# A change to a kernel

A Trainium2 kernel in raw Bass. Each change is traced through the code before it is run; then its result is given, and at the end why.

## The inputs

From the reference program:

~~~python
kernel_name = 'mk_perceiver_d2_seqx_r4_64f019'
~~~

The reference program's inputs, by name, type and shape:

~~~text
x: float32 [16, 64, 256]
ctx_1024: float32 [16, 256, 256]
mask_BxS2_ik0: int32 [16, 256]
L0_xattn_ln_l_w: float32 [256]
L0_xattn_ln_l_b: float32 [256]
L0_xattn_ln_c_w: float32 [256]
L0_xattn_ln_c_b: float32 [256]
L0_xattn_Wq: float32 [256, 1024]
L0_xattn_Wkv: float32 [256, 2048]
L0_xattn_Wo: float32 [1024, 256]
L0_xattn_bo: float32 [256]
L0_attn_wq: float32 [256, 64]
L0_attn_bq: float32 [64]
L0_attn_wqc: float32 [64, 128]
L0_attn_bqc: float32 [128]
L0_attn_wqr: float32 [256, 128]
L0_attn_bqr: float32 [128]
L0_attn_wkv: float32 [256, 64]
L0_attn_bkv: float32 [64]
L0_attn_wkr: float32 [256, 128]
L0_attn_bkr: float32 [128]
L0_attn_wkc: float32 [64, 128]
L0_attn_bkc: float32 [128]
L0_attn_wv: float32 [64, 256]
L0_attn_bv: float32 [256]
L0_attn_wo: float32 [256, 256]
L0_attn_bo: float32 [256]
L0_ffn_ln1_g: float32 [256]
L0_ffn_ln1_b: float32 [256]
L0_ffn_ln2_g: float32 [256]
L0_ffn_ln2_b: float32 [256]
L0_ffn_Wq: float32 [256, 256]
L0_ffn_Wk: float32 [256, 256]
L0_ffn_Wv: float32 [256, 256]
L0_ffn_Wo: float32 [256, 256]
L0_ffn_Wg: float32 [256, 8]
L0_ffn_W1: float32 [8, 256, 1024]
L0_ffn_b1: float32 [8, 1024]
L0_ffn_W2: float32 [8, 1024, 256]
L0_ffn_b2: float32 [8, 256]
L1_xattn_Wq: float32 [256, 256]
L1_xattn_bq: float32 [256]
L1_xattn_Wk: float32 [256, 256]
L1_xattn_bk: float32 [256]
L1_xattn_Wv: float32 [256, 256]
L1_xattn_bv: float32 [256]
L1_xattn_Wo: float32 [256, 256]
L1_xattn_bo: float32 [256]
L1_attn_W_Q: float32 [256, 256]
L1_attn_W_K: float32 [256, 256]
L1_attn_W_V: float32 [256, 256]
L1_attn_W_O: float32 [256, 256]
L1_ffn_k0: bool [512, 1024]
L1_ffn_k1: bool [1024, 1024]
L1_ffn_k2: bool [1024, 256]
L1_ffn_s0: float32 []
L1_ffn_s1: float32 []
L1_ffn_s2: float32 []
~~~

## The kernel

This version passes the check below. Parts that the changes do not touch are left out, as marked.

~~~python
from contextlib import ExitStack
import numpy as np
import concourse.bass as bass
from concourse import mybir
F32 = mybir.dt.float32
F32R = mybir.dt.float32r
BF16 = mybir.dt.bfloat16
U8 = mybir.dt.uint8
U32 = mybir.dt.uint32
I32 = mybir.dt.int32
ALU = mybir.AluOpType
ACT = mybir.ActivationFunctionType
AX_X = mybir.AxisListType.X
P = 128
B, N, D, S = 16, 64, 256, 256
T = B * N // P
KD = D // P
H = 16
INNER = 1024
VW = 66
XVW = 18
# ... lines 22 to 36 left out
def build(nc, a, out):
    with ExitStack() as ctx:
# ... lines 39 to 47 left out
        ps = ctx.enter_context(nc.psum_tensor("ps", [P, 8, 512], F32))
# ... lines 49 to 117 left out
        before = sb("before", [P, P], BF16)
        ones = sb("ones", [P, P], BF16)
# ... lines 120 to 124 left out
        class X0:
            cin = sb("x0cin", [P, 2, 4, D])
            cn = sb("x0cn", [P, 4, D])
            lat = sb("x0lat", [P, D])
# ... lines 129 to 135 left out
            v = sb("x0v", [P, 4, H, VW])
# ... lines 137 to 150 left out
        class SB:
            hT = sb("sa_hT", [P, KD, P])
# ... lines 153 to 156 left out
            v = [sb(f"sa_v{i}", [P, H, XVW]) for i in range(3)]
# ... lines 158 to 161 left out
            rinv = sb("sa_rinv", [P, H])
# ... lines 163 to 202 left out
        class X1:
# ... lines 204 to 209 left out
            v = [sb(f"x1v{i}", [P, 4, H, XVW]) for i in range(2)]
# ... lines 211 to 213 left out
            rinv = sb("x1rinv", [P, H])
# ... lines 215 to 267 left out
        ROW_BASE = {k: i * T for i, k in enumerate(("mla", "ffn", "moe", "x1", "attn", "mlp"))}
        LEAD = 5
        ITEMS = [("mla", _t) for _t in range(LEAD)]
        for _t in range(LEAD, T):
            ITEMS += [("ffn", _t - LEAD), ("mla", _t)]
        LAST_MLA = len(ITEMS) - 1
        ITEMS += [("ffn", _t) for _t in range(T - LEAD, T)] + [("attn", _t) for _t in range(T)]
        SPANS = ((0, 2 * T), (2 * T, 3 * T))
        NEXT = {"mla": "ffn", "ffn": "moe", "attn": "mlp"}
        def is_mla(n):
            return 0 <= n < len(ITEMS) and ITEMS[n][0] == "mla"
        def mla_pair(n):
            return is_mla(n) and is_mla(n + 1)
        def is_ffn(n):
            return 0 <= n < len(ITEMS) and ITEMS[n][0] == "ffn"
        def routed(span, n):
            return span == 0 and n < 2 * T and is_ffn(n)
        ROWS = {(k, _t): n * T + _t for k, n in (("mla", 0), ("mlp", 5)) for _t in range(T)}
# ... lines 286 to 292 stand in the diff
        for _n in range(-2, 2 * T + 2):
            _order += [_n + 3] * (_n + 3 < 2 * T) + [("moe", _n - 2)] * (is_ffn(_n - 2) and _n - 2 < 2 * T)
        ROW_APPLIED = {k: i + 1 for i, k in enumerate(_order)}
        ROW_APPLIED.update({2 * T + _t: 4 * T + _t + 1 for _t in range(T)})
        def row_statistics(dve, src, s, idx):
            dve.wait_ge(rn_rstd, idx + 1)
            dve.sem_inc(dve_go, 1)
            nc.vector.bn_stats(rn_st[:, s, :], src).then_inc(rn_stats, 1)
# ... lines 301 to 327 left out
        class Ring:
            def __init__(self, banks, fills, by_dve, fill, by_act_sem, by_dve_sem, more_by_dve=()):
                self.banks, self.fills, self.fill = banks, fills, fill
# ... lines 331 to 338 left out
            def wait_emptied(self, eng, t, k):
                eng.wait_ge(*self.emptied[self.at[t, k]])
            def wait_filled(self, eng, t, k):
                eng.wait_ge(self.fill, self.at[t, k] + 1)
            def wait_free(self, pe, t, k):
                n = self.at[t, k] - len(self.banks)
                if n >= 0:
                    pe.wait_ge(*self.emptied[n])
        class SA:
            fill = sem("sa_fill")
# ... lines 349 to 361 left out
            exp = sem("sa_exp")
# ... lines 363 to 365 left out
        class C0:
            fill, by_act, by_dve = SA.fill, SA.by_act, SA.by_dve
# ... lines 368 to 372 left out
            ones = sem("c0_ones")
            scores = sem("c0_scores")
            exp = sem("c0_exp")
            clip = sem("c0_clip")
            pv = sem("c0_pv")
# ... lines 378 to 381 left out
        FILLS = [(("x0", 0), k) for k in ("cT0", "cT1", "lat", "q0", "q1") + tuple(f"K{i}" for i in range(4)) + tuple(f"A{g}{par}" for g in range(4) for par in range(2))]
        for t in range(T):
            nxt = t + 1 < T
            FILLS += [(("x0", t), f"v{i}") for i in range(2 * (t > 0), 4)]
            FILLS += [(("x0", t + 1), k) for k in ("cT0", "cT1", "lat") if nxt]
            FILLS += [(("x0", t), f"v{i}") for i in range(4, 8)]
            if nxt:
                FILLS += [(("x0", t + 1), k) for k in ("q0", "q1", "A00", "A01")] + [(("x0", t), "T0")]
                FILLS += [(("x0", t + 1), k) for k in ("A10", "A11", "v0", "A20", "A21")] + [(("x0", t), "T1")]
                FILLS += [(("x0", t + 1), k) for k in ("v1", "A30", "A31")] + [(("x0", t), "y")]
            else:
# ... lines 393 to 406 stand in the diff
            for _n in range(_lo - (0 if _lo else 1), _hi + (1 if _lo else 4)):
                def _at(m, *kinds):
                    return [(m, k) for k in kinds if _lo <= m < _hi]
                def _routed(m, k):
                    return [(m, k)] if routed(_lo, m) else []
                FILLS += _at(_n, "neg")
                FILLS += _at(_n + 2, *(("lat", "rope", "qkc") if is_mla(_n + 2) else ("k", "q"))) + _at(_n - 1, "pv")
                _early = mla_pair(_n + 2)
                FILLS += _routed(_n - 3, "router") + _at(_n + 2, "v") + _at(_n + 3, "hT") * _early + _at(_n - 1, "T", "y")
                FILLS += _at(_n + 3, "hT") * (not _early) + _routed(_n - 2, "mT") + _routed(_n - 3, "rank")
        _more = [(n, "v") for n, (k, _) in enumerate(ITEMS) if k == "mla"] + [(n, k) for n, k in FILLS if k[0] == "A"]
        _more += [(("x1", t), k) for t in range(T) for k in ("cT0", "q", "k1")]
        RS = Ring([ps[:, i, :] for i in range(4)], FILLS, ("cT1", "q1", "K1", "K3", "v1", "v3", "v5", "v7", "T1", "rope", "k", "pv", "y", "router", "rank"),
                  SA.fill, SA.by_act, SA.by_dve, _more)
# ... lines 421 to 423 left out
        def wait_emptied(eng, t, k):
            RS.wait_emptied(eng, ("x0", t), k)
# ... lines 426 to 429 left out
        S_BANK, PV_BANK = (4, 5), 6
        def pe_x0(pe):
            g = X0
            def fill_cT(t, i):
# ... lines 434 to 439 left out
                last.then_inc(C0.fill, 1)
            def fill_lat(t):
                wait_bank(pe, t, "lat")
                dst = bank_of(t, "lat")
                for i in range(KD):
                    last = nc.tensor.transpose(dst[:, i * P:i * P + P], g.lat[:, i * P:i * P + P], ident)
                last.then_inc(C0.fill, 1)
            def fill_q(t, i):
                if i == 0:
                    if t == 0:
                        pe.wait_ge(ld["x0q"], 16)
                    wait_emptied(pe, t, "lat")
# ... lines 452 to 458 left out
                last.then_inc(C0.fill, 1)
            def fill_K(i):
# ... lines 461 to 468 left out
                last.then_inc(C0.fill, 1)
            def fill_A(t, gr):
# ... lines 471 to 480 left out
                for j in range(4):
                    for par in range(2):
# ... lines 483 to 485 left out
                        if j == 3:
                            last.then_inc(C0.fill, 1)
            def fill_v(t, i):
                tok, half = i // 2, i % 2
                if i == 0:
                    pe.wait_ge(C0.cT_lo, t + 1)
                    if t == 0:
                        pe.wait_ge(C0.w_lo, KD)
                wait_bank(pe, t, f"v{i}")
                dst = bank_of(t, f"v{i}")
                hi, lo = g.cT_hi[t % 2], g.cT_lo[t % 2]
                for k in range(KD):
                    for n, (m, w) in enumerate(((hi, g.wv_hi), (hi, g.wv_lo), (lo, g.wv_hi))):
                        last = nc.tensor.matmul(dst, m[:, k, tok * P:tok * P + P], w[:, k, half * 512:half * 512 + 512],
                                                start=(k == 0 and n == 0), stop=(k == KD - 1 and n == 2))
                last.then_inc(C0.fill, 1)
            def scores(t, u):
# ... lines 503 to 506 left out
                if 8 * t + u > 1:
                    pe.wait_ge(C0.exp, 8 * t + u - 1)
# ... lines 509 to 515 left out
            def values(t, pg):
# ... lines 517 to 520 left out
                if pg == 0:
                    if t == 0:
                        pe.wait_ge(C0.ones, 1)
# ... lines 524 to 531 left out
                last.then_inc(C0.pv, 1)
            def fill_T(t, pg):
# ... lines 534 to 538 left out
                last.then_inc(C0.fill, 1)
            def fill_y(t):
                if t == 0:
                    pe.wait_ge(ld["x0o"], 16)
                wait_emptied(pe, t, "T0")
                wait_emptied(pe, t, "T1")
                wait_bank(pe, t, "y")
                for k in range(8):
                    last = nc.tensor.matmul(bank_of(t, "y")[:, 0:D], g.attT[:, k, :], g.wo[:, k, :], start=(k == 0), stop=(k == 7))
                last.then_inc(C0.fill, 1)
# ... lines 549 to 557 left out
            for t in range(T):
                nxt = t + 1 < T
                for i in range(4):
                    if t == 0 or i > 1:
                        fill_v(t, i)
# ... lines 563 to 567 left out
                for i in range(4, 8):
                    fill_v(t, i)
# ... lines 570 to 572 left out
                if nxt:
# ... lines 574 to 579 left out
                    fill_v(t + 1, 0)
                    fill_A(t + 1, 2)
                    fill_T(t, 1)
                    fill_v(t + 1, 1)
                    fill_A(t + 1, 3)
                    fill_y(t)
            return values, fill_T, fill_y
        def act_x0(act):
            g = X0
            def cT(t):
                wait_filled(act, t, "cT0")
                nc.scalar.activation(g.cT[:, 0, :], bank_of(t, "cT0"), ACT.Identity, bias=vec("ln_c_b", 0), scale=vec("ln_c_w", 0)).then_inc(C0.by_act, 1)
            def lat(t):
                wait_filled(act, t, "lat")
                for i in range(KD):
                    last = nc.scalar.activation(g.latT[:, i, :], bank_of(t, "lat")[:, i * P:i * P + P], ACT.Identity,
# ... lines 596 to 609 left out
            def v(t, i):
                wait_filled(act, t, f"v{i}")
                nc.scalar.activation(g.v[:, i // 2, 0:8, 0:64], bank_of(t, f"v{i}").rearrange("p (h d) -> p h d", h=8), ACT.Copy).then_inc(C0.by_act, 1)
            def exp(t, u):
                act.wait_ge(C0.scores, 8 * t + u + 1)
                nc.scalar.activation(g.pT[:, u, :], ps[:, S_BANK[u % 2], :], ACT.Exp, scale=64.0 ** -0.5).then_inc(C0.exp, 1)
# ... lines 616 to 619 left out
            lat(0)
# ... lines 621 to 628 left out
            for t in range(T):
# ... lines 630 to 632 left out
                exp(t, 0)
                exp(t, 1)
                v(t, 2)
                exp(t, 2)
                exp(t, 3)
                if nxt:
                    cT(t + 1)
                    lat(t + 1)
                v(t, 4)
                exp(t, 4)
                exp(t, 5)
                v(t, 6)
                exp(t, 6)
                exp(t, 7)
# ... lines 647 to 665 left out
        def dve_x0(dve):
            g = X0
            def norm(t, part):
                xt = x[:, t, :]
                srcs = [g.cin[:, t % 2, k, :] for k in range(4)] + [xt]
                dsts = [g.cn[:, k, :] for k in range(4)] + [g.lat[:, :]]
# ... lines 672 to 676 left out
                elif part == 2:
                    if t > 0:
                        wait_filled(dve, t - 1, "lat")
                    ln_apply(dve, srcs, dsts, 2 * t)
                    dve.wait_ge(ln_done, 2 * t + 1)
                    ln_statistics(dve, [g.lat[:, :]], 2 * t + 1)
                else:
                    ln_apply(dve, [g.lat[:, :]], [g.lat[:, :]], 2 * t + 1)
            def cT(t):
                wait_filled(dve, t, "cT1")
                nc.vector.tensor_scalar(g.cT[:, 1, :], bank_of(t, "cT1"), vec("ln_c_w", 1), vec("ln_c_b", 1), ALU.mult, ALU.add).then_inc(C0.by_dve, 1)
                wait_emptied(dve, t, "cT0")
                wait_emptied(dve, t, "cT1")
# ... lines 690 to 705 left out
            def v(t, i):
                wait_filled(dve, t, f"v{i}")
                nc.vector.tensor_copy(g.v[:, i // 2, 8:16, 0:64], bank_of(t, f"v{i}").rearrange("p (h d) -> p h d", h=8)).then_inc(C0.by_dve, 1)
            def attend(t, pg):
                n = 2 * t + pg
                dve.wait_ge(C0.pv, n + 1)
                pv = ps[:, PV_BANK:PV_BANK + 2, 0:4 * VW].rearrange("p a (j d) -> p a j d", j=4)
                nc.vector.reciprocal(g.rinv[:, :, :], pv[:, :, :, 64]).then_inc(C0.rinv, 1)
                dve.wait_ge(C0.rinv, n + 1)
                nc.vector.tensor_tensor(g.att[:, 4 * pg:4 * pg + 4, :].rearrange("p j (a d) -> p a j d", a=2), pv[:, :, :, 0:64],
                                        g.rinv[:, :, :].rearrange("p a (j o) -> p a j o", o=1).broadcast_to((P, 2, 4, 64)), ALU.mult).then_inc(C0.att, 1)
# ... lines 717 to 719 left out
            def residual(t):
                xt = x[:, t, :]
                wait_filled(dve, t, "y")
                nc.vector.tensor_tensor(xt, bank_of(t, "y")[:, 0:D], xt, ALU.add).then_inc(C0.by_dve, 1)
                wait_emptied(dve, t, "y")
                nc.vector.tensor_tensor(xt, xt, rows[:, 0, :], ALU.add).then_inc(C0.x_done, 1)
                dve.wait_ge(C0.x_done, t + 1)
                row_statistics(dve, xt, t % 2, ROW_BASE["mla"] + t)
# ... lines 728 to 730 left out
            nc.vector.memset(g.v[:, :, :, 64:VW], 1.0).then_inc(C0.ones, 1)
# ... lines 732 to 743 left out
            for t in range(T):
# ... lines 745 to 760 left out
                attend(t, 0)
                if nxt:
                    q(t + 1)
                    A_lower(t + 1, 0)
                    attend(t, 1)
# ... lines 766 to 770 left out
                    residual(t)
                if t == 1:
                    self_tables(dve)
            return attend, attT, residual
        def pool_x0(pool):
            g = X0
            low, high = float(np.exp(np.float32(-11.0))), float(np.exp(np.float32(11.0)))
            def clip(t, u):
                pool.wait_ge(C0.exp, 8 * t + u + 1)
# ... lines 780 to 784 left out
            nc.gpsimd.memset(ones[:, :], 1.0).then_inc(pool_setup, 1)
            pool.wait_ge(pool_setup, 6)
            nc.gpsimd.affine_select(before[:, :], ones[:, :], [[1, P]], ALU.is_ge, 0.0, base=-1, channel_multiplier=-1).then_inc(pool_setup, 1)
# ... lines 788 to 795 left out
        class C1:
            fill, by_act, by_dve = SA.fill, SA.by_act, SA.by_dve
            w_hi = sem("c1_w_hi")
            w_lo = sem("c1_w_lo")
            ones = sem("c1_ones")
# ... lines 801 to 806 left out
            exp = sem("c1_exp")
            rinv = sem("c1_rinv")
            y_add = sem("c1_y_add")
            x_done = sem("c1_x_done")
        class R1:
            def bank(t, k):
                return RS.bank(("x1", t), k)
            def wait_emptied(eng, t, k):
                RS.wait_emptied(eng, ("x1", t), k)
            def wait_filled(eng, t, k):
                RS.wait_filled(eng, ("x1", t), k)
            def wait_free(pe, t, k):
                RS.wait_free(pe, ("x1", t), k)
        Q1 = ps[:, 4:8, :]
        def pe_x1(pe):
            g = X1
            def fill_cT(t, i):
# ... lines 824 to 828 left out
                last.then_inc(C1.fill, 1)
            def fill_lat(t):
                pe.wait_ge(rn_done, ROW_BASE["x1"] + t + 1)
                R1.wait_free(pe, t, "lat")
                for i in range(KD):
                    last = nc.tensor.transpose(R1.bank(t, "lat")[:, i * P:i * P + P], h[:, i * P:i * P + P], ident)
                last.then_inc(C1.fill, 1)
            def fill_q(t):
                R1.wait_emptied(pe, t, "lat")
# ... lines 838 to 842 left out
                last.then_inc(C1.fill, 1)
            def fill_k(t, i):
                if i == 0:
# ... lines 846 to 848 left out
                    R1.wait_emptied(pe, t, "cT0")
                    R1.wait_emptied(pe, t, "cT1")
# ... lines 851 to 855 left out
                last.then_inc(C1.fill, 1)
            def fill_v(t, i):
                R1.wait_free(pe, t, f"v{i}")
                for j in range(2):
                    tok = 2 * i + j
                    for k in range(KD):
                        for n, (m, w) in enumerate(((g.cT_hi, g.w_hi), (g.cT_hi, g.w_lo), (g.cT_lo, g.w_hi))):
                            last = nc.tensor.matmul(R1.bank(t, f"v{i}")[:, j * D:j * D + D], m[:, k, tok * P:tok * P + P], w[:, k, 1, :],
                                                    start=(k == 0 and n == 0), stop=(k == KD - 1 and n == 2))
                last.then_inc(C1.fill, 1)
            def quad_free(t, b, of_exp):
                if of_exp:
                    pe.wait_ge(C1.max, 2 * t + 2) if b == 0 else pe.wait_ge(C1.exp, 4 * t + 2)
                elif b == 1:
                    pe.wait_ge(C1.max, 2 * t + 1)
                elif t > 0:
                    pe.wait_ge(C1.exp, 4 * t)
            def scores(t, b):
                quad_free(t, b, False)
                if b == 0:
                    R1.wait_emptied(pe, t, "q")
                    R1.wait_emptied(pe, t, "k0")
                    R1.wait_emptied(pe, t, "k1")
# ... lines 879 to 889 left out
            def fill_neg(t, b):
                pe.wait_ge(C1.neg, 2 * t + b + 1)
                R1.wait_free(pe, t, f"neg{b}")
                nc.tensor.transpose(R1.bank(t, f"neg{b}")[:, 0:N].bitcast(BF16), g.neg[b][:, :, :].rearrange("p r c -> p (r c)"), identb[:, :]).then_inc(C1.fill, 1)
            def exponents(t, b):
                R1.wait_emptied(pe, t, f"neg{b}")
                quad_free(t, b, True)
                for kt in range(2):
                    keys = slice(b * S + kt * P, b * S + kt * P + P)
                    for hf in range(2):
                        at0 = (2 * kt + hf) * P
                        for r in range(4):
                            nc.tensor.matmul(Q1[:, r, at0:at0 + P], pick_row[32 * r:32 * r + 32, hf, :], g.negT[b][32 * r:32 * r + 32, :],
                                             start=True, stop=False, skip_group_check=True)
                        for r in range(4):
                            last = nc.tensor.matmul(Q1[:, r, at0:at0 + P], g.kT[t % 2][32 * r:32 * r + 32, hf, keys],
# ... lines 906 to 926 stand in the diff
                for i in range(KD):
                    last = nc.tensor.transpose(R1.bank(t, "T")[:, i * P:i * P + P], g.att[:, i * P:i * P + P], ident)
                last.then_inc(C1.fill, 1)
            def fill_y(t):
                R1.wait_emptied(pe, t, "T")
                R1.wait_free(pe, t, "y")
                for k in range(KD):
                    last = nc.tensor.matmul(R1.bank(t, "y")[:, 0:D], g.attT[:, k, :], xw[:, k, 3, :], start=(k == 0), stop=(k == KD - 1))
                last.then_inc(C1.fill, 1)
            def tiles():
                fill_k(0, 0)
                fill_k(0, 1)
                fill_v(0, 0)
                fill_v(0, 1)
                fill_lat(0)
                fill_q(0)
                for t in range(T - 1):
# ... lines 944 to 964 stand in the diff
                return scores, fill_pv, fill_neg, fill_T, exponents, fill_y
            return fill_cT, tiles
        def act_x1(act):
            g = X1
            def cT_upper(t, i):
                R1.wait_filled(act, t, f"cT{i}")
                if t > 0:
                    R1.wait_filled(act, t - 1, "v1")
                nc.scalar.activation(g.cT_hi[:, i, :], R1.bank(t, f"cT{i}"), ACT.Copy).then_inc(C1.cT_hi, 1)
            def lat(t):
                R1.wait_filled(act, t, "lat")
                nc.scalar.activation(g.latT[:, :, :], R1.bank(t, "lat")[:, 0:D], ACT.Copy).then_inc(C1.by_act, 1)
            def k(t):
                R1.wait_filled(act, t, "k0")
                nc.scalar.activation(g.kT[t % 2][:, 0, :], R1.bank(t, "k0"), ACT.Identity, bias=vec("xbk", 0)).then_inc(C1.by_act, 1)
            def v(t):
                R1.wait_filled(act, t, "v0")
                nc.scalar.activation(g.v[t % 2][:, 0:2, :, 0:16], R1.bank(t, "v0").rearrange("p (k h d) -> p k h d", k=2, d=16), ACT.Copy).then_inc(C1.by_act, 1)
# ... lines 983 to 985 left out
            def exps(t, b):
                act.wait_ge(C1.e_ps, 2 * t + b + 1)
                if t > 0:
                    R1.wait_filled(act, t - 1, "pv")
                for kt in range(2):
                    nc.scalar.activation(g.pT[:, b, kt, :, :, :].rearrange("p r f n -> p r (f n)"), Q1[:, :, kt * S:kt * S + S], ACT.Exp,
                                         bias=maskT[:, 2 * t + b, kt:kt + 1], scale=0.25).then_inc(C1.exp, 1)
# ... lines 993 to 997 left out
            def tiles():
                k(0)
                v(0)
                lat(0)
                for t in range(T - 1):
# ... lines 1003 to 1007 left out
                    lat(t + 1)
# ... lines 1009 to 1015 left out
        def dve_x1(dve):
# ... lines 1017 to 1020 left out
            def norm(t):
                if t > 0:
                    R1.wait_filled(dve, t - 1, "lat")
                row_apply(dve, t, x[:, t, :], [h[:, :]], "x1")
# ... lines 1025 to 1033 left out
            def k(t):
                R1.wait_filled(dve, t, "k1")
                nc.vector.tensor_scalar(g.kT[t % 2][:, 1, :], R1.bank(t, "k1"), vec("xbk", 1), None, ALU.add).then_inc(C1.by_dve, 1)
            def v(t):
                R1.wait_filled(dve, t, "v1")
                nc.vector.tensor_copy(g.v[t % 2][:, 2:4, :, 0:16], R1.bank(t, "v1").rearrange("p (k h d) -> p k h d", k=2, d=16)).then_inc(C1.by_dve, 1)
# ... lines 1040 to 1049 left out
            def attend(t):
                R1.wait_filled(dve, t, "pv")
                if t > 0:
                    R1.wait_filled(dve, t - 1, "T")
                pv = R1.bank(t, "pv")[:, 0:H * XVW].rearrange("p (h d) -> p h d", h=H)
                nc.vector.reciprocal(g.rinv[:, :], pv[:, :, 16]).then_inc(C1.rinv, 1)
                dve.wait_ge(C1.rinv, t + 1)
                nc.vector.tensor_tensor(g.att[:, :].rearrange("p (h d) -> p h d", h=H), pv[:, :, 0:16],
                                        g.rinv[:, :].rearrange("p (h o) -> p h o", o=1).broadcast_to((P, H, 16)), ALU.mult).then_inc(C1.by_dve, 1)
            def residual(t):
                xt = x[:, t, :]
                R1.wait_filled(dve, t, "y")
                nc.vector.tensor_tensor(xt, R1.bank(t, "y")[:, 0:D], xt, ALU.add).then_inc(C1.by_dve, 1)
                R1.wait_emptied(dve, t, "y")
                nc.vector.tensor_tensor(xt, xt, rows[:, 2, :], ALU.add).then_inc(C1.x_done, 1)
                dve.wait_ge(C1.x_done, t + 1)
                idx = X1_ROWS["attn", t]
                row_statistics(dve, xt, idx % 2, idx)
            def combine(t):
                moe_combine(dve, t, X1_ROWS["x1", t])
            def tiles():
# ... lines 1071 to 1073 left out
                    last = nc.vector.memset(g.neg[i][:, :, :], 0.0)
                last.then_inc(C1.ones, 1)
                k(0)
                combine(0)
                v(0)
                norm(0)
                q(0)
                combine(1)
# ... lines 1082 to 1099 stand in the diff
        def pool_x1(pool):
            for t in range(4):
                moe_collect(pool, t)
            for phase, t in X1_ROWS:
                row_rstd(pool, t, X1_ROWS[phase, t] % 2, phase, X1_ROWS[phase, t])
                if phase == "x1" and t + 4 < T:
                    moe_collect(pool, t + 4)
        y_at = ctx_views(a["ctx_1024"])
        def pe_self(pe, span, last):
# ... lines 1109 to 1112 left out
            def fill_hT(n):
                pe.wait_ge(rn_done, ROW_APPLIED[n])
                RS.wait_free(pe, n, "hT")
                for k in range(KD):
                    last = nc.tensor.transpose(RS.bank(n, "hT")[:, k * P:k * P + P], h[:, k * P:k * P + P], ident)
                last.then_inc(SA.fill, 1)
            def fill_lat(n):
                RS.wait_emptied(pe, n, "hT")
                RS.wait_free(pe, n, "lat")
                for k in range(KD):
                    last = nc.tensor.matmul(RS.bank(n, "lat")[:, 0:P], w_mla[:, k, 0:P], g.hT[:, k, :], start=(k == 0), stop=(k == 1))
                last.then_inc(SA.fill, 1)
            def fill_rope(n):
                RS.wait_free(pe, n, "rope")
                for i in range(4):
                    for k in range(KD):
                        last = nc.tensor.matmul(RS.bank(n, "rope")[:, i * P:i * P + P], w_mla[:, k, P + i * P:2 * P + i * P], g.hT[:, k, :],
                                                start=(k == 0), stop=(k == 1))
                last.then_inc(SA.fill, 1)
            def fill_qkc(n):
                RS.wait_emptied(pe, n, "lat")
# ... lines 1134 to 1136 left out
                last.then_inc(SA.fill, 1)
            def fill_qk(n, what):
                if what == "k":
                    RS.wait_emptied(pe, n, "hT")
                RS.wait_free(pe, n, what)
                for i in range(KD):
                    for k in range(KD):
                        last = nc.tensor.matmul(RS.bank(n, what)[:, i * P:i * P + P], square(n)[:, k, "qk".index(what), i * P:i * P + P], g.hT[:, k, :],
                                                start=(k == 0), stop=(k == 1))
                last.then_inc(SA.fill, 1)
            def fill_v(n):
                RS.wait_free(pe, n, "v")
                if ITEMS[n][0] == "mla":
                    last = nc.tensor.matmul(RS.bank(n, "v")[:, 0:D], g.cqkvT[:, :], w_mlac[:, 2 * P:2 * P + D], start=True, stop=True)
                else:
                    for k in range(KD):
                        last = nc.tensor.matmul(RS.bank(n, "v")[:, 0:D], g.hT[:, k, :], square(n)[:, k, 2, :], start=(k == 0), stop=(k == 1))
                last.then_inc(SA.fill, 1)
            def scores(n):
                mla = ITEMS[n][0] == "mla"
                if n > lo + 1:
                    pe.wait_ge(SA.exp, n - 1)
                elif n > lo:
                    pe.wait_ge(SA.max, n)
                elif n > 0:
                    pe.wait_ge(C1.exp, 4 * T)
                else:
                    pe.wait_ge(C0.exp, 8 * T)
# ... lines 1165 to 1182 left out
            def fill_neg(n):
                pe.wait_ge(SA.neg, n + 1)
                RS.wait_free(pe, n, "neg")
                nc.tensor.transpose(RS.bank(n, "neg")[:, 0:N].bitcast(BF16), g.neg[:, :, :].rearrange("p r c -> p (r c)"), identb[:, :]).then_inc(SA.fill, 1)
            def exponents(n):
# ... lines 1188 to 1190 left out
                else:
                    pe.wait_ge(SA.exp, n)
# ... lines 1193 to 1207 left out
            def fill_pv(n, hf):
                if hf == 0:
                    pe.wait_ge(SA.exp, n + 1)
                    RS.wait_emptied(pe, n, "v")
                    RS.wait_free(pe, n, "pv")
                for hd in range(8 * hf, 8 * hf + 8):
                    r, par = hd // 2 % 4, hd % 2
                    for b in range(2):
                        rows_b = slice(64 * b, 64 * b + 64)
                        at_p = hf * P + par * N
                        last = nc.tensor.matmul(RS.bank(n, "pv")[rows_b, hd * XVW:hd * XVW + XVW], g.pT[rows_b, r, at_p:at_p + N], g.v[n % 3][rows_b, hd, :],
                                                start=True, stop=True, skip_group_check=True)
                if hf == 1:
                    last.then_inc(SA.fill, 1)
            def fill_T(n):
                RS.wait_emptied(pe, n, "pv")
                RS.wait_free(pe, n, "T")
                for k in range(KD):
                    last = nc.tensor.transpose(RS.bank(n, "T")[:, k * P:k * P + P], g.att[:, k * P:k * P + P], ident)
                last.then_inc(SA.fill, 1)
            def fill_y(n):
                RS.wait_emptied(pe, n, "T")
                RS.wait_free(pe, n, "y")
                for k in range(KD):
                    w = w_mlao[:, k, :] if ITEMS[n][0] == "mla" else square(n)[:, k, 3, :]
                    last = nc.tensor.matmul(RS.bank(n, "y")[:, 0:D], g.attT[:, k, :], w, start=(k == 0), stop=(k == 1))
                last.then_inc(SA.fill, 1)
            def fill_mT(n):
# ... lines 1236 to 1239 left out
                last.then_inc(SA.fill, 1)
            def fill_router(n):
# ... lines 1242 to 1245 left out
                last.then_inc(SA.fill, 1)
            def fill_rank(n):
# ... lines 1248 to 1252 left out
                if t > 0:
                    nc.tensor.matmul(dst[:, 0:E], ones[:, :], picked_to[:, t - 1, :], start=False, stop=True)
                nc.tensor.matmul(dst[:, E:2 * E], ones[:, :], picked_to[:, t, :], start=True, stop=True, skip_group_check=True).then_inc(SA.fill, 1)
            pe.wait_ge(SA.ready, span + 1)
            if span == 0:
# ... lines 1258 to 1263 left out
                fill_hT(lo)
# ... lines 1265 to 1267 left out
                x0_values(T - 1, 1)
                fill_qkc(lo)
                fill_v(lo)
                x0_T(T - 1, 1)
                fill_hT(lo + 1)
                x0_y(T - 1)
            else:
# ... lines 1275 to 1300 stand in the diff
                here, ahead, front, back = lo <= n < hi, lo <= n + 1 < hi, n + 2 < hi, lo <= n - 1 < hi
                if here:
                    fill_neg(n)
                if is_mla(n + 2):
                    fill_lat(n + 2)
                    if ahead:
                        scores(n + 1)
                    fill_rope(n + 2)
                    if back:
                        fill_pv(n - 1, 0)
                    fill_qkc(n + 2)
                    if back:
                        fill_pv(n - 1, 1)
                else:
                    if ahead:
                        scores(n + 1)
                    if front:
                        fill_qk(n + 2, "k")
                    if back:
                        fill_pv(n - 1, 0)
                    if front:
                        fill_qk(n + 2, "q")
                    if back:
                        fill_pv(n - 1, 1)
                if routed(span, n - 3):
                    fill_router(n - 3)
                if front:
                    fill_v(n + 2)
                early = mla_pair(n + 2)
                if early:
                    fill_hT(n + 3)
# ... lines 1332 to 1335 left out
                if back:
                    fill_y(n - 1)
                if not early and n + 3 < hi:
                    fill_hT(n + 3)
# ... lines 1340 to 1343 left out
        def act_self(act, span, last):
            lo, hi = SPANS[span]
            g = SB
            def hT(n):
                RS.wait_filled(act, n, "hT")
                bank = RS.bank(n, "hT")
                if ITEMS[n][0] == "ffn":
                    for k in range(KD):
                        last = nc.scalar.activation(g.hT[:, k, :], bank[:, k * P:k * P + P], ACT.Identity, bias=vec("ln1_b", k), scale=vec("ln1_g", k))
                else:
                    last = nc.scalar.activation(g.hT[:, :, :], bank[:, 0:D].rearrange("p (k n) -> p k n", k=KD), ACT.Copy)
                last.then_inc(SA.by_act, 1)
            def lat(n):
                RS.wait_filled(act, n, "lat")
                nc.scalar.activation(g.cqkvT[:, :], RS.bank(n, "lat")[:, 0:P], ACT.Gelu, bias=vec("bqkv")).then_inc(SA.by_act, 1)
# ... lines 1359 to 1376 left out
            def v(n):
                RS.wait_filled(act, n, "v")
                nc.scalar.activation(g.v[n % 3][:, :, 0:16], RS.bank(n, "v")[:, 0:D].rearrange("p (h d) -> p h d", h=H), ACT.Copy).then_inc(SA.by_act, 1)
# ... lines 1380 to 1382 left out
            def exps(n):
                act.wait_ge(SA.e_ps, n + 1)
                nc.scalar.activation(g.pT[:, :, :], QS[:, :, 0:D], ACT.Exp, scale=0.25).then_inc(SA.exp, 1)
# ... lines 1386 to 1399 left out
            if span == 0:
                act.wait_ge(SA.tables, 2)
                hT(lo)
                last(T - 1)
                lat(lo)
                qkc(lo)
                rope(lo)
                hT(lo + 1)
            else:
                act.wait_ge(pool_setup, 9)
                x1_neg, x1_attT, x1_exps = last
                t = T - 1
                hT(lo)
                x1_neg(t, 0)
                x1_attT(t - 1)
                q(lo)
                x1_neg(t, 1)
                x1_exps(t, 0)
                v(lo)
# ... lines 1419 to 1426 stand in the diff
                if here:
                    neg(n)
                if is_mla(n + 2):
                    lat(n + 2)
                    qkc(n + 2)
                    rope(n + 2)
                    if mla_pair(n + 2):
                        hT(n + 3)
# ... lines 1435 to 1442 left out
                if n + 3 < hi and not mla_pair(n + 2):
                    hT(n + 3)
# ... lines 1445 to 1452 left out
        def dve_self(dve, span, last):
            lo, hi = SPANS[span]
            g = SB
            def norm(n):
                stage, t = ITEMS[n]
                if n > lo:
                    RS.wait_filled(dve, n - 1, "hT")
# ... lines 1460 to 1469 left out
            def v(n):
                RS.wait_filled(dve, n, "v")
                nc.vector.tensor_copy(g.v[n % 3][:, :, 0:16], RS.bank(n, "v")[:, 0:D].rearrange("p (h d) -> p h d", h=H)).then_inc(SA.by_dve, 1)
            def k(n):
                RS.wait_filled(dve, n, "k")
                nc.vector.tensor_copy(g.kT[n % 3][:, :, :], RS.bank(n, "k")[:, 0:D].rearrange("p (k n) -> p k n", k=KD)).then_inc(SA.by_dve, 1)
# ... lines 1476 to 1484 left out
            def attend(n):
                RS.wait_filled(dve, n, "pv")
                if n > lo:
                    RS.wait_filled(dve, n - 1, "T")
                pv = RS.bank(n, "pv")[:, 0:H * XVW].rearrange("p (h d) -> p h d", h=H)
                nc.vector.reciprocal(g.rinv[:, :], pv[:, :, 16]).then_inc(SA.rinv, 1)
                dve.wait_ge(SA.rinv, n + 1)
                nc.vector.tensor_tensor(g.att[:, :].rearrange("p (h d) -> p h d", h=H), pv[:, :, 0:16],
                                        g.rinv[:, :].rearrange("p (h o) -> p h o", o=1).broadcast_to((P, H, 16)), ALU.mult).then_inc(SA.by_dve, 1)
            def residual(n):
                stage, t = ITEMS[n]
                dst = u[:, t, :] if stage == "ffn" else x[:, t, :]
                RS.wait_filled(dve, n, "y")
                if stage == "mla":
                    dve.wait_ge(SA.x_bias, t + 1)
                nc.vector.tensor_tensor(dst, RS.bank(n, "y")[:, 0:D], dst, ALU.add).then_inc(SA.by_dve, 1)
                RS.wait_emptied(dve, n, "y")
                idx = ROWS[NEXT[stage], t]
                row_statistics(dve, dst, idx % 2, idx)
# ... lines 1504 to 1510 left out
            if span == 1:
                R1.wait_filled(dve, T - 1, "lat")
# ... lines 1513 to 1515 left out
                x0_attend, x0_attT, x0_residual = last
                rotate(lo)
                x0_attend(T - 1, 1)
                v(lo)
                norm(lo + 1)
                x0_attT(T - 1)
                x0_residual(T - 1)
            else:
# ... lines 1524 to 1533 stand in the diff
                maximum(lo)
                norm(lo + 2)
                x1_residual(t)
            for n in range(lo - (1, 0)[span], hi + (4, 1)[span]):
                ahead, front, back = lo <= n + 1 < hi, n + 2 < hi, lo <= n - 1 < hi
                if ahead:
                    maximum(n + 1)
                if is_mla(n + 2):
# ... lines 1542 to 1546 left out
                if back:
                    attend(n - 1)
# ... lines 1549 to 1556 left out
                if back:
                    residual(n - 1)
# ... lines 1559 to 1601 left out
        class MO:
# ... lines 1603 to 1609 left out
            exp = sem("mo_exp")
# ... lines 1611 to 1635 left out
        for _t in range(T):
            ROUTE.update({(_t, k): len(ROUTE) + i + 1 for i, k in enumerate(ROUTE_TILE)})
        ROUTE.update({(T, k): len(ROUTE) + i + 1 for i, k in enumerate(ROUTE_END)})
        TOP = {(_t, k): 3 * _t + i + 1 for _t in range(T) for i, k in enumerate(("top", "topf", "pick"))}
# ... lines 1640 to 1819 left out
        def act_moe(act, x1_cT):
            act.wait_ge(MO.route, ROUTE[T, "diff"])
            nc.scalar.activation(gexp[:, :], gexp[:, :], ACT.Exp).then_inc(MO.exp, 1)
# ... lines 1823 to 1875 left out
        def dve_moe(dve, x1_cT):
# ... lines 1877 to 1899 left out
            def gates():
                dve.wait_ge(MO.exp, 1)
# ... lines 1902 to 2111 left out
        def _(sp):
# ... lines 2113 to 2205 left out
            for t in range(2, T):
                R1.wait_filled(sp, t - 2, "cT1")
# ... lines 2208 to 2236 left out
        def _(act):
# ... lines 2238 to 2242 left out
            x1 = x1_tiles()
            act_self(act, 1, x1)
            act_ff(act)
        @block.vector
        def _(dve):
# ... lines 2248 to 2260 left out
            x1 = x1_tiles()
            dve_self(dve, 1, x1)
            dve_ff(dve)
        @block.tensor
        def _(pe):
# ... lines 2266 to 2270 left out
            x1 = x1_tiles()
            pe_self(pe, 1, x1)
# ... lines 2273 to 2275 left out
def _tables(i):
# ... lines 2277 to 2288 left out
    half = lambda v: np.concatenate([v[64:], v[:64]])
    vecs = {"ln_l_w": i["L0_xattn_ln_l_w"], "ln_l_b": i["L0_xattn_ln_l_b"], "ln_c_w": i["L0_xattn_ln_c_w"], "ln_c_b": i["L0_xattn_ln_c_b"],
            "bqkv": np.concatenate([i["L0_attn_bq"], i["L0_attn_bkv"]]), "bqc": i["L0_attn_bqc"], "bkc": i["L0_attn_bkc"],
            "bqr": i["L0_attn_bqr"], "bqs": half(i["L0_attn_bqr"]), "bkr": i["L0_attn_bkr"], "bks": half(i["L0_attn_bkr"]),
# ... lines 2293 to 2317 left out
~~~

## The check

Each version is built for the chip and then run in the instruction-level simulator with its race detector on. The run must end, and the outputs must be finite and agree with the reference within bounds. A version can fail by a data race, a semaphore race, a deadlock, NaN or inf, wrong values, a read of memory that it has not written, or a refusal by the build. The simulator fills memory that was never written with NaN and refuses most reads of bytes that still belong to an earlier tile.

## Change 1, to the kernel above

~~~diff
--- before.py
+++ after.py
@@ -286,7 +286,7 @@
         ROWS.update({(NEXT[k], _t): T + n for n, (k, _t) in enumerate(ITEMS[:2 * T])})
         _order = [("x1", 0), ("x1", 1)]
         for _t in range(T):
-            _order += [("x1", _t + 2)] * (_t + 2 < T) + [("attn", _t - 1)] * (_t > 0)
+            _order += [("attn", _t - 1)] * (_t > 0) + [("x1", _t + 2)] * (_t + 2 < T)
         X1_ROWS = {k: 3 * T + n for n, k in enumerate(_order + [("attn", T - 1)])}
         ROWS.update(X1_ROWS)
         _order = [0]
@@ -393,14 +393,13 @@
                 FILLS += [(0, "hT"), (("x0", t), "T0"), (0, "lat"), (0, "rope"), (0, "qkc"), (0, "v"), (("x0", t), "T1"), (1, "hT"), (("x0", t), "y")]
         X1_FILLS = [(("x1", 0), k) for k in ("cT0", "cT1", "k0", "k1", "v0", "v1", "lat", "q")]
         for t in range(T - 1):
-            X1_FILLS += [(("x1", t - 1), "pv")] * (t > 0) + [(("x1", t + 1), "cT0"), (("x1", t + 1), "cT1"), (("x1", t), "neg0")]
-            X1_FILLS += [(("x1", t - 1), "T")] * (t > 0) + [(("x1", t + 1), "lat"), (("x1", t + 1), "k0"), (("x1", t), "neg1")]
-            X1_FILLS += [(("x1", t + 1), "k1"), (("x1", t + 1), "q")] + [(("x1", t - 1), "y")] * (t > 0)
-            X1_FILLS += [(("x1", t + 1), "v0"), (("x1", t + 1), "v1")]
+            X1_FILLS += [(("x1", t + 1), "cT0"), (("x1", t + 1), "cT1")] + [(("x1", t - 1), "pv")] * (t > 0) + [(("x1", t), "neg0")]
+            X1_FILLS += [(("x1", t - 1), "T")] * (t > 0) + [(("x1", t + 1), "lat"), (("x1", t + 1), "k0")] + [(("x1", t - 1), "y")] * (t > 0)
+            X1_FILLS += [(("x1", t), "neg1"), (("x1", t + 1), "k1"), (("x1", t + 1), "q"), (("x1", t + 1), "v0"), (("x1", t + 1), "v1")]
         _lo = 2 * T
-        X1_FILLS += [(("x1", T - 2), "pv"), (_lo, "hT"), (("x1", T - 1), "neg0"), (("x1", T - 2), "T"), (_lo, "k"), (_lo, "q"), (("x1", T - 1), "neg1"),
-                     (_lo, "v"), (_lo + 1, "hT"), (("x1", T - 2), "y"), (_lo + 1, "k"), (_lo + 1, "q"), (("x1", T - 1), "pv"), (("x1", T - 1), "T"),
-                     (_lo + 1, "v"), (("x1", T - 1), "y"), (_lo + 2, "hT")]
+        X1_FILLS += [(_lo, "hT"), (_lo, "k"), (("x1", T - 2), "pv"), (("x1", T - 1), "neg0"), (("x1", T - 2), "T"), (_lo, "q"), (("x1", T - 2), "y"),
+                     (("x1", T - 1), "neg1"), (_lo, "v"), (_lo + 1, "hT"), (_lo + 1, "k"), (_lo + 1, "q"), (("x1", T - 1), "pv"), (_lo + 1, "v"),
+                     (("x1", T - 1), "T"), (("x1", T - 1), "y"), (_lo + 2, "hT")]
         for _lo, _hi in SPANS:
             if _lo:
                 FILLS += X1_FILLS
@@ -906,21 +905,23 @@
                                                     g.qbd[t % 2][32 * r:32 * r + 32, hf, b, :, :].rearrange("p a n -> p (a n)"),
                                                     start=False, stop=True, skip_group_check=True)
                 last.then_inc(C1.e_ps, 1)
-            def fill_pv(t):
-                pe.wait_ge(C1.exp, 4 * t + 4)
-                if t == 0:
-                    pe.wait_ge(C1.ones, 1)
-                R1.wait_emptied(pe, t, "v0")
-                R1.wait_emptied(pe, t, "v1")
-                R1.wait_free(pe, t, "pv")
-                for hd in range(H):
+            def fill_pv(t, half):
+                if half == 0:
+                    pe.wait_ge(C1.exp, 4 * t + 4)
+                    if t == 0:
+                        pe.wait_ge(C1.ones, 1)
+                    R1.wait_emptied(pe, t, "v0")
+                    R1.wait_emptied(pe, t, "v1")
+                    R1.wait_free(pe, t, "pv")
+                for hd in range(8 * half, 8 * half + 8):
                     hf, r, par = hd // 8, hd // 2 % 4, hd % 2
                     for kt in range(2):
                         for b in range(2):
                             last = nc.tensor.matmul(R1.bank(t, "pv")[64 * b:64 * b + 64, hd * XVW:hd * XVW + XVW],
                                                     g.pT[:, b, kt, r, hf, par * N:par * N + N], g.v[t % 2][:, 2 * b + kt, hd, :],
                                                     start=(kt == 0), stop=(kt == 1), skip_group_check=True)
-                last.then_inc(C1.fill, 1)
+                if half == 1:
+                    last.then_inc(C1.fill, 1)
             def fill_T(t):
                 R1.wait_emptied(pe, t, "pv")
                 R1.wait_free(pe, t, "T")
@@ -944,21 +945,23 @@
                     old = t > 0
                     scores(t, 0)
                     if old:
-                        fill_pv(t - 1)
+                        fill_pv(t - 1, 0)
                     fill_cT(t + 1, 0)
                     fill_cT(t + 1, 1)
+                    if old:
+                        fill_pv(t - 1, 1)
                     scores(t, 1)
                     fill_neg(t, 0)
                     if old:
                         fill_T(t - 1)
                     fill_lat(t + 1)
                     fill_k(t + 1, 0)
+                    if old:
+                        fill_y(t - 1)
                     fill_neg(t, 1)
                     exponents(t, 0)
                     fill_k(t + 1, 1)
                     fill_q(t + 1)
-                    if old:
-                        fill_y(t - 1)
                     exponents(t, 1)
                     fill_v(t + 1, 0)
                     fill_v(t + 1, 1)
@@ -1082,18 +1085,18 @@
                 dve.wait_ge(C1.ones, 1)
                 for t in range(T - 1):
                     maximum(t, 0)
-                    if t > 0:
-                        attend(t - 1)
                     norm(t + 1)
                     cT_lower(t + 1, 0)
                     cT_lower(t + 1, 1)
+                    if t > 0:
+                        attend(t - 1)
                     maximum(t, 1)
+                    if t > 0:
+                        residual(t - 1)
                     if t + 2 < T:
                         combine(t + 2)
                     k(t + 1)
                     q(t + 1)
-                    if t > 0:
-                        residual(t - 1)
                     v(t + 1)
                 return maximum, attend, residual
             return cT_lower, tiles
@@ -1275,26 +1278,28 @@
                 pe.wait_ge(ld["sq1"], 64)
                 x1_scores, x1_pv, x1_neg, x1_T, x1_exponents, x1_y = last
                 t = T - 1
+                fill_hT(lo)
                 x1_scores(t, 0)
-                x1_pv(t - 1)
-                fill_hT(lo)
+                x1_pv(t - 1, 0)
+                fill_qk(lo, "k")
+                x1_pv(t - 1, 1)
                 x1_scores(t, 1)
                 x1_neg(t, 0)
                 x1_T(t - 1)
-                fill_qk(lo, "k")
                 fill_qk(lo, "q")
+                x1_y(t - 1)
                 x1_neg(t, 1)
                 x1_exponents(t, 0)
                 fill_v(lo)
                 fill_hT(lo + 1)
-                x1_y(t - 1)
+                fill_qk(lo + 1, "k")
                 x1_exponents(t, 1)
-                fill_qk(lo + 1, "k")
                 fill_qk(lo + 1, "q")
-                x1_pv(t)
+                x1_pv(t, 0)
+                fill_v(lo + 1)
+                x1_pv(t, 1)
                 scores(lo)
                 x1_T(t)
-                fill_v(lo + 1)
                 x1_y(t)
                 fill_hT(lo + 2)
             for n in range(lo - (1, 0)[span], hi + (4, 1)[span]):
@@ -1419,8 +1424,8 @@
                 hT(lo + 1)
                 x1_exps(t, 1)
                 q(lo + 1)
+                v(lo + 1)
                 x1_attT(t)
-                v(lo + 1)
                 hT(lo + 2)
             for n in range(lo - (1, 0)[span], hi + (2, 1)[span]):
                 here, front, back = lo <= n < hi, n + 2 < hi, lo <= n - 1 < hi
@@ -1524,10 +1529,10 @@
                 x1_maximum, x1_attend, x1_residual = last
                 t = T - 1
                 x1_maximum(t, 0)
+                k(lo)
                 x1_attend(t - 1)
                 x1_maximum(t, 1)
                 norm(lo + 1)
-                k(lo)
                 x1_residual(t - 1)
                 k(lo + 1)
                 x1_attend(t)
~~~

### Trace

1. Hunks in order.
- `_order`: `("attn", t-1)` now precedes `("x1", t+2)`; this renumbers `X1_ROWS` and the `rn_st` slots `idx % 2`.
- `X1_FILLS`: new ring order for x1 tiles and for the hand-over to span 1; this alters `at`, bank choice and `fill`/emptied counts on `ps` banks 0 to 3 for entries that move.
- `fill_pv(t, half)`: eight heads per call; the waits go with half 0, the increment with half 1.
- `tiles` in `pe_x1`: pv halves surround `fill_cT`; `fill_y(t - 1)` moves before `fill_neg(t, 1)`.
- `dve_x1`: attend after `cT_lower`; residual after `maximum(t, 1)`.
- `pe_self`, span 1: hand-over reordered; `fill_v(lo + 1)` sits between the halves of `x1_pv(t, ...)`.
- `act_self`: `v(lo + 1)` before `x1_attT(t)`.
- `dve_self`: `k(lo)` before `x1_attend(t - 1)`.

2. Row order, with T = 16*64/128 = 8. The new list is x1 0, x1 1, x1 2, attn 0, x1 3, attn 1, and so on to x1 7, attn 5, attn 6, attn 7. DVE issues combine(0), combine(1); at t=0 combine(2); at t=1 residual(0), combine(3); at t=5 residual(4), combine(7); at t=6 residual(5) only. The hand-over gives residual(6) and residual(7). The indices run 24, 25, 26, 27 and upward in exactly the issue order, and `pool_x1` iterates the same dict. `norm(t + 1)` needs x1 t+1, whose combine came one iteration earlier. The body of `moe_combine` is left out, but the numbering itself agrees.

3. Steady iteration, fill order. The convention comes from `wait_filled`: `eng.wait_ge(self.fill, self.at[t, k] + 1)`. One shared count is used (`fill, by_act, by_dve = SA.fill, SA.by_act, SA.by_dve`), so PE increments must follow list order.
For t=3 the list is cT0(4), cT1(4), pv(2), neg0(3), T(2), lat(4), k0(4), y(2), neg1(3), k1(4), q(4), v0(4), v1(4). PE issues pv half 0 (no increment), cT0, cT1, pv half 1 (increment), neg0, T, lat, k0, y, neg1, k1, q, v0, v1. The orders agree. At t=0 the pv, T and y entries are absent from both.

4. Are the banks free in that iteration? Number the fills 0 to 12. pv (2) needs v0 of the previous iteration emptied, even though half 0 starts before cT0; `R1.wait_free(pe, t, "pv")` sits in half 0, so it covers both halves. T (4) needs cT0, lat needs cT1, k0 needs pv, y needs neg0, neg1 needs T, k1 needs lat, q needs k0, v0 needs y, v1 needs neg1.
All are emptied by work reachable earlier. One dependence cannot be confirmed: T now needs `cT_lower`, hence ACT's `cT_upper`, and ACT lines 1003 to 1007 are left out. If ACT ran attT(t-1) ahead of `cT_upper` it would stall; the lines do not show this.

5. Drain order in the steady part. DVE drains cT0, cT1, pv, y, k1, q, v1. The list filtered to DVE kinds (`cT1`, `k`-type entries in `_more`, `pv`, `y`, `v1`) gives cT0, cT1, pv, y, k1, q, v1, the same. For ACT the filter gives neg0, T, lat, k0, neg1, v0, unchanged from before.

6. Operands shared across the split. `g.pT` is rewritten by `exps(t, b)`, which waits for `R1.wait_filled(act, t - 1, "pv")`; in the steady loop that count is reached only by half 1. `g.v[t % 2]` is rewritten for t+1 after `v0`/`v1` of t+1 fill, and PE matmuls complete in program order, so both halves of pv(t-1) have finished. Each head and batch has its own start/stop pair inside one half, so the split tears no accumulation group.

7. Hand-over, first part. The list is hT(lo), k(lo), pv(6), neg0(7), T(6), q(lo), y(6), neg1(7), v(lo), hT(lo+1), k(lo+1), q(lo+1). PE increments: hT(lo), k(lo) between the halves, pv(6) at half 1, neg0, T, q, y, neg1, v(lo), hT(lo+1), k(lo+1), q(lo+1). They agree; k(lo) is listed before pv(6), as the interleave requires.

8. Hand-over, second part. The list continues `(("x1", T - 1), "pv"), (_lo + 1, "v"), (("x1", T - 1), "T")`. PE runs `x1_pv(t, 0)`, `fill_v(lo + 1)`, `x1_pv(t, 1)`. Half 0 increments nothing; `fill_v` ends in `last.then_inc(SA.fill, 1)`; half 1 increments after it. Does this keep list order? Let pv(7) stand at p, so v(lo+1) stands at p+1.
After q(lo+1) the count is p. The increment to p+1 comes from v(lo+1), and the one to p+2 from pv(7) half 1. The two entries are swapped against the increments.

9. Who is hurt? DVE's `attend(7)` does `R1.wait_filled(dve, t, "pv")`, that is fill >= p+1. This is met when fill_v(lo+1) finishes, with heads 8 to 15 of pv(7) not yet known to be written. Its other fill wait is T(6), long past. It then runs `nc.vector.reciprocal(g.rinv[:, :], pv[:, :, 16])` over all 16 heads, and the multiply reads `pv[:, :, 0:16]`.
PE meanwhile issues the 32 matmuls of half 1 into the same bank p % 4, columns 144 to 287, all partitions. No semaphore orders them. The Trainium skill's page on PSUM says that TensorE writing while VectorE reads one bank and quadrant is a collision, not something the hardware arbitrates. `C1.rinv` orders only DVE with itself.

10. Could anything delay DVE until half 1 is done? Before attend(7), DVE does `k(lo + 1)`, an earlier fill than pv(7). Half 1 has no wait of its own and nothing DVE waits on comes from it except the count p+2, which attend does not ask for. The race stays open.

11. Remaining places. ACT's v(lo+1) waits for p+2, later than needed and harmless. Its empties are q(lo+1), v(lo+1), T(7), hT(lo+2), in list order. DVE's empties are k(lo), pv(6), y(6), k(lo+1), pv(7), y(7), in list order. `fill_v(lo + 1)` needs bank (p+1) % 4 free from hT(lo+1), which ACT has emptied, and that bank differs from pv's. `scores(lo)` waits for `C1.exp` 4*T, already reached. No cycle appears in the printed code.

12. Weighing. The steady loop is consistent, with one unseen ACT order as a small deadlock risk. The hand-over lets `attend(T - 1)` start on the increment of `fill_v(lo + 1)`, while half 1 of pv(T-1) still writes the bank. No edge orders the two on any schedule, so the race detector should report PE writes against DVE reads in PSUM. Stale heads and wrong values would be the consequence, met later. The forecast is a data race.

Verdict before the run: it fails with a data race (chance of passing: 4 in 100).

### Result

The version failed with a data race.

~~~text
PsumBankConflict: PSUM bank conflict (core 0): DVE READ(ps) and the earlier PE WRITE(ps) both use PSUM bank 0, partitions 0-31, and nothing orders them: the earlier instruction is PE instruction #6692 and engine DVE is only synchronized with PE instructions through #6687.
Prior Instruction I-14119 :  PE Matmult out=[dt.float32@ps_set+162:[[4096, 64], [1, 18]]] in=[dt.float32@x1v1_220_set+162:[[1152, 128], [1, 18]], dt.float32@x1pT_229_set+192:[[4096, 128], [1, 64]]] start_tensor_calc=True stop_tensor_calc=False tile_size=(128, 64) tile_position=(0, 0) 
Current Instruction I-5643 : DVE Reciprocal wait:S[sa_fill]>=457 out=[dt.float32@x1rinv_226_set:[[16, 128], [1, 16]]] in=[dt.float32@ps_set+16:[[4096, 128], [18, 16]]]  update:S[c1_rinv]++1
~~~

## Trying a fix

Steps 8 and 9 found this. `sa_fill` >= 457 is p+1 with p = 456, bank 0; `fill_v(lo + 1)` supplies it, its last matmul fitting PE #6687. Four head-8 matmuls later, #6692 writes head 9 at column 162, unordered with `reciprocal`. Swapping the two list entries keeps the interleave.

~~~diff
--- before.py
+++ after.py
@@ -399,5 +399,5 @@
         _lo = 2 * T
         X1_FILLS += [(_lo, "hT"), (_lo, "k"), (("x1", T - 2), "pv"), (("x1", T - 1), "neg0"), (("x1", T - 2), "T"), (_lo, "q"), (("x1", T - 2), "y"),
-                     (("x1", T - 1), "neg1"), (_lo, "v"), (_lo + 1, "hT"), (_lo + 1, "k"), (_lo + 1, "q"), (("x1", T - 1), "pv"), (_lo + 1, "v"),
+                     (("x1", T - 1), "neg1"), (_lo, "v"), (_lo + 1, "hT"), (_lo + 1, "k"), (_lo + 1, "q"), (_lo + 1, "v"), (("x1", T - 1), "pv"),
                      (("x1", T - 1), "T"), (("x1", T - 1), "y"), (_lo + 2, "hT")]
         for _lo, _hi in SPANS:
~~~

The list now gives `fill_v(lo + 1)` count 457 and half 1 count 458, so `attend(T - 1)` waits for all sixteen heads. Bank 0 goes to v and bank 1 to pv; their previous tenants, v(lo) and hT(lo+1), are emptied by ACT beforehand. The order within each emptying engine is unchanged, and the total is too. The remaining risk is the ACT order in the lines left out, or a second fault that the first one hid. Chance of passing: 88 in 100.

The patched version passed the check.

The run confirms that the patched version passes the check; no chip ran it. The swap cures the fault and gives up nothing: the value fill stays between the halves.

The cause's "457 is p+1 with p = 456" is false. The printed lists put T(6) at 456 and pv(7) at 464, so 457 is the T(6) wait, and pv's was 465. It is 465, not 457, that `fill_v(lo + 1)` supplied too early. The forecast's "count 457" and "count 458" are really 465 and 466. Its banks are right.

## Why change 1 failed

The deciding rule comes from the code: one shared count serves all fills, so increments must follow list order, because `wait_filled` asks for `self.at[t, k] + 1`. The starting kernel was protected by its unsplit `fill_pv`, which incremented after all heads and before the v fill.

A chip would be harmed (not run): heads 8 to 15 can be read before they are written, and the collision that step 9 cites mostly gives wrong data.

The trace in hindsight. The forecast was right. Step 8 decided it, by setting the list order against the increments; step 9 followed it to `attend(7)` and to the columns that half 1 writes.

Step 4 left ACT's order open, because lines there are left out, and step 2 rested on an unseen `moe_combine`. The patched version keeps both as they were and passes, so neither fails in the simulator. The bank p % 4 of step 9 is confirmed as 0, with p = 464 by the count of the lists.

To carry over. When a fill that increments a shared counter once at its end is split around another fill, compare the list that assigns the counts with the order of the increments, not the order in which the fills begin.
